# A change to a kernel

A Trainium2 kernel in Tile. Each change is traced through the code before it is run; then its result is given, and at the end why.

## The inputs

From the reference program:

~~~python
kernel_name = 'mk_prb_d1_jaxref_r8_d39e0a'
_drawn_inputs = setup_inputs
def setup_inputs(seed: int=0):
    np.random.seed(seed)
    _w = jnp.asarray
    def _L0_attn_setup():
        import jax, jax.numpy as jnp
        import numpy as np
        NUM_BUCKETS = 63
        def _rp_bucket(N):
            rel = jnp.arange(N)[None, :] - jnp.arange(N)[:, None]
            half = NUM_BUCKETS // 2
            return (jnp.clip(rel, -half, half) + half).astype(jnp.int32)
        key = jax.random.key(seed)
        ks = jax.random.split(key, 7)
        B, N, C, H = (4, 128, 128, 16)
        hd = C // H
        g = lambda k, shp, sc: jax.random.normal(k, shp, jnp.float32) * sc
        return {'x': g(ks[0], (B, N, C), 1.0), 'w_qkv': g(ks[1], (3 * C, C), C ** (-0.5)), 'w_proj': g(ks[2], (C, C), C ** (-0.5)), 'b_proj': jnp.zeros((C,), jnp.float32), 'rpe_q_table': g(ks[3], (H, hd, NUM_BUCKETS), 0.02), 'rpe_k_table': g(ks[4], (H, hd, NUM_BUCKETS), 0.02), 'rpe_v_table': g(ks[5], (H, NUM_BUCKETS, hd), 0.02)}
    _L0_attn_in = _L0_attn_setup()
    def _L0_ffn_setup():
        import jax, jax.numpy as jnp
        import numpy as np
        E = 64
        K = 6
        CAP = 64
        ROUTE_SCALE = 1.0
        key = jax.random.key(seed)
        ks = jax.random.split(key, 9)
        B, S, D, I = (2, 128, 128, 88)
        SI = 2 * I
        s = 0.02
        return {'x': jax.random.normal(ks[0], (B, S, D), jnp.float32), 'gate_w': jax.random.normal(ks[1], (E, D), jnp.float32) * s, 'gate_b': jnp.zeros((E,), jnp.float32), 'w1': jax.random.normal(ks[2], (E, I, D), jnp.float32) * s, 'w2': jax.random.normal(ks[3], (E, D, I), jnp.float32) * s, 'w3': jax.random.normal(ks[4], (E, I, D), jnp.float32) * s, 'ws1': jax.random.normal(ks[5], (SI, D), jnp.float32) * s, 'ws2': jax.random.normal(ks[6], (D, SI), jnp.float32) * s, 'ws3': jax.random.normal(ks[7], (SI, D), jnp.float32) * s}
    _L0_ffn_in = _L0_ffn_setup()
    _d = {'L0_attn_x': _L0_attn_in['x'], 'L0_attn_w_qkv': _L0_attn_in['w_qkv'], 'L0_attn_w_proj': _L0_attn_in['w_proj'], 'L0_attn_b_proj': _L0_attn_in['b_proj'], 'L0_attn_rpe_q_table': _L0_attn_in['rpe_q_table'], 'L0_attn_rpe_k_table': _L0_attn_in['rpe_k_table'], 'L0_attn_rpe_v_table': _L0_attn_in['rpe_v_table'], 'L0_ffn_gate_w': _L0_ffn_in['gate_w'], 'L0_ffn_gate_b': _L0_ffn_in['gate_b'], 'L0_ffn_w1': _L0_ffn_in['w1'], 'L0_ffn_w2': _L0_ffn_in['w2'], 'L0_ffn_w3': _L0_ffn_in['w3'], 'L0_ffn_ws1': _L0_ffn_in['ws1'], 'L0_ffn_ws2': _L0_ffn_in['ws2'], 'L0_ffn_ws3': _L0_ffn_in['ws3']}
    _x0 = _d['L0_attn_x']
    _d['L0_attn_x'] = jax.random.normal(jax.random.fold_in(jax.random.key(seed), 1), (4, 1024, 128), dtype=_x0.dtype)
    del _x0
    return _d
def setup_inputs(seed=0):
    import zlib
    import numpy as np
    out = dict(_drawn_inputs(seed))
    spreads = {'L0_attn_b_proj': (0.0, 0.367), 'L0_ffn_gate_b': (0.0, 0.8)}
    factors = {'L0_attn_rpe_q_table': 39.96,
     'L0_attn_rpe_k_table': 64.0,
     'L0_attn_rpe_v_table': 16.493,
     'L0_ffn_gate_w': 8.0,
     'L0_ffn_w1': 8.0,
     'L0_ffn_w2': 8.0,
     'L0_ffn_w3': 8.0,
     'L0_ffn_ws1': 8.0,
     'L0_ffn_ws2': 8.0,
     'L0_ffn_ws3': 8.0}
    for name, (base, spread) in spreads.items():
        noise = np.random.default_rng([zlib.crc32(name.encode()), seed]).standard_normal(out[name].shape)
        drawn = base * np.exp(spread * noise) if base else spread * noise
        out[name] = jnp.asarray(drawn.astype(out[name].dtype))
    for name, factor in factors.items():
        out[name] = (out[name] * factor).astype(out[name].dtype)
    return out
~~~

## The kernel

This version passes the check below. Parts that the changes do not touch are left out, as marked.

~~~python
from contextlib import ExitStack
import numpy as np
import concourse.bass as bass
import concourse.tile as tile
from concourse import mybir
from concourse._compat import with_exitstack
F32 = mybir.dt.float32
I32 = mybir.dt.int32
AF = mybir.ActivationFunctionType
ALU = mybir.AluOpType
AX = mybir.AxisListType
P = 128
B, N, C = 4, 1024, 128
T = B * N
H, HD = 16, 8
PAD = 32
NP = N + 2 * PAD
SCALE = HD ** -0.5
EXT = 191
NEG = -1.0e30
E, TOPK, CAP, FI, SI = 64, 6, 64, 88, 176
UNITS = 16
SLOTS = 32
@with_exitstack
def attention_moe_kernel(ctx: ExitStack, tc: tile.TileContext, ins: dict, out: bass.AP):
    nc = tc.nc
    pe, act, dve, pool = nc.tensor, nc.scalar, nc.vector, nc.gpsimd
    ctx.enter_context(tc.manual_schedule(engines={mybir.EngineType.PE}))
    def mm(o, lhsT, rhs, start, stop=True):
        pe.matmul(o, lhsT, rhs, start=start, stop=stop, skip_group_check=True)
    def flip(o, in_, start):
# ... lines 32 to 41 stand in the diff
        eng.dma_start(t, src)
        return t
    xacc = cp.tile([P, T // P, C], F32, name="xacc")
    x_t = ins["x"].rearrange("(n p) c -> p n c", p=P)
    for b in range(B):
        (nc.sync if b % 2 == 0 else nc.scalar).dma_start(xacc[:, 8 * b : 8 * b + 8, :], x_t[:, 8 * b : 8 * b + 8, :])
# ... lines 48 to 60 stand in the diff
    wv = load("w_v", nc.sync)
    wp = load("w_proj", nc.sync)
    rv_ul = cp.tile([P, 2, 4, 36], F32, name="rv_ul")
    nc.sync.dma_start(rv_ul.rearrange("p a g r -> p (a g r)"), ins["rv_ul"].partition_broadcast(P))
    b_proj = cp.tile([P, C], F32, name="b_proj")
# ... lines 66 to 79 stand in the diff
            selv = sel.rearrange("p (h r) -> p h r", r=32)
            for r, s in cols:
# ... lines 82 to 88 stand in the diff
    s_d = nc.dram_tensor("s_rows", (2, 4, N), F32).ap()
    r_d = nc.dram_tensor("r_rows", (2, 4, N), F32).ap()
    def rows_of(d, b):
        return d[N * b : N * b + N, :].rearrange("(n p) c -> p n c", p=P)
    xnT = cp.tile([P, B, NP], F32, name="xnT")
    pool.memset(xnT[:, :, 0:PAD], 0.0)
    pool.memset(xnT[:, :, PAD + N : NP], 0.0)
    def layer_norm(b):
        mv = wk.tile([P, 8, 2], F32, tag="mv", name=f"mv{b}")
        for t in range(8):
            st = wk.tile([P, 6], F32, tag="st", name=f"st{b}_{t}", bufs=4)
            dve.bn_stats(st, xacc[:, 8 * b + t, :])
            dve.bn_aggr(mv[:, t, :], st)
        rstd = wk.tile([P, 8], F32, tag="rstd", name=f"rstd{b}")
# ... lines 103 to 109 stand in the diff
            flip(px[:, t // 4, 128 * (t % 4) : 128 * (t % 4) + 128], xn, t % 4 == 0)
        xv = xacc[:, 8 * b : 8 * b + 8, :]
        pool.tensor_tensor(xv, xv, b_proj.unsqueeze(1).to_broadcast([P, 8, C]), ALU.add)
        nc.sync.dma_start(rows_of(xs_d, b)[:, :, 0:C], xr)
        act.copy(xnT[:, b, PAD : PAD + N], px.rearrange("p c i -> p (c i)"))
    gather_i = cp.tile([CAP, E], I32, name="gather_i")
    scatter_i = cp.tile([CAP, E], I32, name="scatter_i")
    def zero_rows():
        zero = wk.tile([P, 8, C], F32, tag="o", name="zero", bufs=2)
        pool.memset(zero, 0.0)
        nc.sync.dma_start(xs_d[T : T + 1, :], zero.rearrange("p n c -> p (n c)")[0:1, 0 : C + E])
        for b in range(B):
# ... lines 122 to 131 stand in the diff
        dve.tensor_tensor(sc, lg, red[:, 0].unsqueeze(2).to_broadcast([P, 8, E]), ALU.subtract)
        act.activation(sc, sc, AF.Exp)
        yield
        dve.tensor_reduce(red[:, 1], sc, axis=AX.X, op=ALU.add)
        dve.reciprocal(red[:, 1], red[:, 1])
        dve.tensor_tensor(sc, sc, red[:, 1].unsqueeze(2).to_broadcast([P, 8, E]), ALU.mult)
        nc.sync.dma_start(rows_of(xs_d, b)[:, :, C : C + E], sc)
        bi = rp.tile([P, 8, E], F32, tag="bi", name=f"bi{b}")
        mr = rp.tile([P, 8, E], F32, tag="mr", name=f"mr{b}")
        dve.tensor_tensor(bi, sc, gb.unsqueeze(1).to_broadcast([P, 8, E]), ALU.add)
        for k in range(TOPK):
            yield
            dve.reduce_max(red[:, 0], bi, axis=AX.X)
            dve.tensor_tensor(mr, bi, red[:, 0].unsqueeze(2).to_broadcast([P, 8, E]), ALU.is_equal)
            dve.tensor_tensor(mr, mr, back.unsqueeze(1).to_broadcast([P, 8, E]), ALU.mult)
# ... lines 147 to 153 left out
        pk = psum(f"pkey{b}")
        for t in range(8):
            mm(pk[kr, t // 4, 128 * (t % 4) : 128 * (t % 4) + 128], mr[:, t, :], ident, t % 4 == 0)
        act.copy(key[kr, N * (b % 2) : N * (b % 2) + N], pk[kr].rearrange("p c i -> p (c i)"))
        yield
    def slots(rp, key, slot_c):
        part = rp.tile([P, CAP], F32, name="part")
        both = rp.tile([E, 2, CAP], F32, name="both")
        first = rp.tile([E, CAP], F32, name="first")
        for k in range(CAP // 8):
            dve.max(part[:, 8 * k : 8 * k + 8], key)
            dve.match_replace(key, part[:, 8 * k : 8 * k + 8], key, 0.0)
            yield
        for k in range(2):
            nc.sync.dma_start(both[:, k, :], part[E * k : E * k + E, :])
        yield
        flat = both.rearrange("e k c -> e (k c)")
# ... lines 171 to 182 stand in the diff
        yield
    def routing_setup(rp):
        gw = load("gate_w", nc.sync, p=rp)
        gb = rp.tile([P, E], F32, name="gb")
        nc.sync.dma_start(gb, ins["gate_b"].partition_broadcast(P))
        back = rp.tile([P, E], F32, name="back")
        nc.sync.dma_start(back, ins["back"].partition_broadcast(P))
        tok_val = load("tok_val", nc.sync, p=rp)
        slot_c = load("slot_c", nc.sync, p=rp)
        key = rp.tile([P, T // 2], F32, name="key")
        return key, gw, gb, back, tok_val, slot_c
# ... lines 194 to 200 stand in the diff
    def load_experts(mp, q):
        es = slice(4 * q, 4 * q + 4)
        w1 = mp.tile([C, 4, FI], F32, tag="w1", name=f"w1_{q}")
        w3 = mp.tile([C, 4, FI], F32, tag="w3", name=f"w3_{q}")
        w2 = mp.tile([FI, 4, C], F32, tag="w2", name=f"w2_{q}")
        nc.sync.dma_start(w1, ins["w1"][:, es, :])
        nc.sync.dma_start(w3, ins["w3"][:, es, :])
        nc.sync.dma_start(w2, ins["w2"][:, es, :])
        xg = mp.tile([CAP, 4, C + E], F32, tag="xg", name=f"xg{q}")
        for e in range(4):
            pool.indirect_dma_start(
                out=xg[:, e, :], out_offset=None, in_=xs_d[:, :],
                in_offset=bass.IndirectOffsetOnAxis(ap=gather_i[:, 4 * q + e : 4 * q + e + 1], axis=0),
# ... lines 214 to 239 stand in the diff
                in_=yw[:, e, :], in_offset=None, compute_op=ALU.add,
            )
        yield
    def shared(mp, k):
        b, c = divmod(k, 2)
        xc = xnT[:, b, PAD + 512 * c : PAD + 512 * c + 512]
        zs = wk.tile([FI, 2, 512], F32, tag="zs", name=f"zs{k}", bufs=1)
        for f in range(2):
# ... lines 248 to 277 stand in the diff
        nc.sync.dma_start(wt, bass.AP(ins["rv_ext"].tensor, 4 * hg * EXT * HD, [[HD, P], [EXT * HD, 4], [1, 512]]))
        return wt
    one9 = cp.tile([P, 288], F32, name="one9")
    nc.scalar.dma_start(one9, ins["one9"].partition_broadcast(P))
    v0s = []
    for k in range(2):
        v0 = cp.tile([P, 2, 4, 32], F32, name=f"v0_{k}")
        pool.memset(v0, 0.0)
        v0s.append(v0)
    def project(u, U):
        hg, b = divmod(u, B)
# ... lines 289 to 310 stand in the diff
            mm(pv[:, t // 8, 36 * (t % 8) : 36 * (t % 8) + 36], xnT[:, b, 64 * t : 64 * t + 128], wvg, t % 8 == 0)
        for m in range(8):
            o = 288 + 36 * (m % 4)
            mm(pv[:, m // 4, o : o + 36], xnT[:, b, PAD + 128 * m : PAD + 128 * m + 128], wvg, False)
        vn = wk.tile([P, 16, 36], F32, tag="vn", name=f"vn{u}")
        vf = wk.tile([P, 2, 8, 36], F32, tag="vf", name=f"vf{u}")
        dve.tensor_tensor(vn.rearrange("p (c n) r -> p c (n r)", c=2), pv[:, :, 0:288],
                          one9.unsqueeze(1).to_broadcast([P, 2, 288]), ALU.add)
        v0 = v0s[u % 2]
        for a in range(2):
            far = pv[:, :, 288:432].rearrange("p c (n r) -> p c n r", r=36)
            rv = rv_ul[:, a, hg, :]
# ... lines 323 to 398 stand in the diff
            for e in range(2):
                flip(pt[:, e, 128 * n4 : 128 * n4 + 128], U.nt[p, c][:, e, 128 * n4 : 128 * n4 + 128], True)
# ... lines 401 to 457 stand in the diff
        k0 = 128 * m
        first = m == 0
        for a, i0, i1 in ((0, 0, k0 + 64), (1, k0 + 64, N)):
            s, t = max(i0, lo), min(i1, hi)
            if s >= t:
                continue
            for p in range(2):
                for e, h in heads(p):
                    v = U.v0[:, a, h, :] if m == 0 else U.vf[:, a, m, 9 * h : 9 * h + 9]
                    w = 32 if m == 0 else 9
                    mm(U.acc[32 * h : 32 * h + w, s - lo : t - lo], v, et[p][:, e, s - lo : t - lo], first)
            first = False
    def near_exp(u, U, c):
        for p in range(2):
            mb = wk.tile([P, 2, 512], F32, tag="mb", name=f"mb{u}_{p}_{c}", bufs=1)
            d = m_d[u % 2]
            nc.sync.dma_start(mb, bass.AP(d.tensor, (u % 2) * 4 * N + 2 * p * N + 512 * c, [[0, P], [N, 2], [1, 512]]))
            nt = U.nt[p, c]
# ... lines 476 to 496 stand in the diff
        nc.sync.dma_start(s_d[k], o.rearrange("(h r) i -> h r i", r=32)[:, 8, :])
        rs = wk.tile([P, 32], F32, tag="rs", name=f"rs{u}")
# ... lines 499 to 512 stand in the diff
            mm(pp[:, t // 4, 128 * (t % 4) : 128 * (t % 4) + 128], o[:, 128 * t : 128 * t + 128], wp[:, hg, :], t % 4 == 0)
        xv = xacc[:, 8 * b : 8 * b + 8, :].rearrange("p n c -> p (n c)")
        dve.tensor_tensor(xv, xv, pp.rearrange("p c i -> p (c i)"), ALU.add)
        yield
    route_ctx = ExitStack()
    rp = route_ctx.enter_context(tc.tile_pool(name="route", bufs=1))
    layer_norm(0)
    routing = routing_setup(rp)
    units = [Unit() for _ in range(UNITS)]
    tabs, wts = {0: score_tables(0)}, {}
    mp = None
    loaded = {}
    def side(u):
        if u < 0:
            zero_rows()
            for b in range(1, B):
                layer_norm(b)
                yield
        elif u < 4:
            yield from route(u, rp, *routing)
            if u == 3:
                yield from slots(rp, routing[0], routing[5])
        k = u - 5
        if 3 < u < 12:
            for q in (2 * k + 2, 2 * k + 3):
                loaded[q] = load_experts(mp, q)
        if 0 <= k < 8:
            for q in (2 * k, 2 * k + 1):
                yield from experts(mp, q, *loaded.pop(q))
            yield from shared(mp, k)
    def woven(*lists):
        done, at = [0] * len(lists), [0] * len(lists)
        while True:
            left = [j for j in range(len(lists)) if at[j] < len(lists[j])]
            if not left:
                return
            j = min(left, key=lambda j: done[j])
            width, emit = lists[j][at[j]]
# ... lines 551 to 615 stand in the diff
            project(u + 2, units[u + 2])
            if (u + 2) % B == 0:
                tabs[(u + 2) // B] = score_tables((u + 2) // B)
        if V and (u + 1) % B == 0:
            wts[(u + 1) // B] = value_table((u + 1) // B)
    project(0, units[0])
    for u in range(-1, UNITS):
        period(u)
        if u == 3:
            route_ctx.close()
            mp = ctx.enter_context(tc.tile_pool(name="moe", bufs=2))
    for _ in finish(UNITS - 1, units[UNITS - 1]):
# ... lines 628 to 634 stand in the diff
def constants():
    f = np.float32
    p = np.arange(P)
    d = {"ident": np.eye(P, dtype=f)}
    h8, d8 = p // HD, p % HD
    sel = np.zeros((P, 512), f)
    sel[p, 32 * h8 + d8] = 1.0
# ... lines 642 to 662 stand in the diff
    d["slot_c"] = np.arange(CAP, dtype=f)[:, None]
    return d
def layouts(a):
    d = {}
    d["x"] = a["L0_attn_x"].reshape(T, C)
    w = a["L0_attn_w_qkv"]
    d["w_q"], d["w_k"] = w[0:C], w[C : 2 * C]
    d["w_v"] = np.pad(w[2 * C :].T.reshape(C, H, HD), ((0, 0), (0, 0), (0, 1))).reshape(C, H * 9)
    wp = a["L0_attn_w_proj"].T.reshape(4, 4, HD, C)
    d["w_proj"] = np.pad(wp, ((0, 0), (0, 0), (0, 24), (0, 0))).reshape(4, P, C).transpose(1, 0, 2)
    d["b_proj"] = a["L0_attn_b_proj"]
    rq, rk, rv = (a[f"L0_attn_rpe_{n}_table"] for n in "qkv")
    d["tab_ends"] = np.stack([rk[:, :, 0], rk[:, :, 62], rq[:, :, 0], rq[:, :, 62]], -1).reshape(P, 4)
    ext = (EXT - 63) // 2
# ... lines 677 to 701 left out
~~~

## The check

Each version is built for the chip and then run in the instruction-level simulator with its race detector on. The run must end, and the outputs must be finite and agree with the reference within bounds. A version can fail by a data race, a semaphore race, a deadlock, NaN or inf, wrong values, a read of memory that it has not written, or a refusal by the build. The simulator fills memory that was never written with NaN and refuses most reads of bytes that still belong to an earlier tile. Tile gives a tile its slot at its first write; tiles of one tag take their slots in the order in which the code first writes them, while other ready work may be reordered; a deadlock over slots is found when the kernel is built.

## Change 1, to the kernel above

~~~diff
--- before.py
+++ after.py
@@ -32,10 +32,13 @@
         pe.matmul(o, in_, ident, start=start, stop=True, is_transpose=True, skip_group_check=True)
     cp = ctx.enter_context(tc.tile_pool(name="const", bufs=1))
     wk = ctx.enter_context(tc.tile_pool(name="work", bufs=2))
-    ps = ctx.enter_context(tc.tile_pool(name="ps", bufs=3, space=bass.MemoryType.PSUM))
-    pacc = ctx.enter_context(tc.tile_pool(name="acc", bufs=2, space=bass.MemoryType.PSUM))
+    ps2 = ctx.enter_context(tc.tile_pool(name="ps2", bufs=2, space=bass.MemoryType.PSUM))
+    ps1 = ctx.enter_context(tc.tile_pool(name="ps1", bufs=3, space=bass.MemoryType.PSUM))
+    pacc = ctx.enter_context(tc.tile_pool(name="acc", bufs=1, space=bass.MemoryType.PSUM))
     def psum(name):
-        return ps.tile([P, 2, 512], F32, tag="ps", name=name)
+        return ps2.tile([P, 2, 512], F32, tag="ps2", name=name)
+    def bank(name):
+        return ps1.tile([P, 512], F32, tag="ps1", name=name)
     def load(name, eng, src=None, shape=None, p=None):
         src = ins[name] if src is None else src
         t = (p or cp).tile(list(src.shape) if shape is None else shape, F32, tag=name, name=name)
@@ -48,13 +51,10 @@
     ident = load("ident", nc.scalar)
     eps = cp.tile([P, 1], F32, name="eps")
     dve.memset(eps, 1e-5)
-    rep_sel = load("rep_sel", nc.scalar)
     mask_q = load("mask_q", nc.scalar)
     mask_k = load("mask_k", nc.scalar)
-    mask_s = load("mask_s", nc.scalar)
     s_sel = load("s_sel", nc.scalar)
     scl_u = load("scl_u", nc.scalar)
-    ck = load("ck", nc.scalar)
     pat_u = load("pat_u", nc.scalar)
     pat_l = load("pat_l", nc.scalar)
     pat_k = load("pat_k", nc.scalar)
@@ -66,14 +66,16 @@
     nc.sync.dma_start(b_proj, ins["b_proj"].partition_broadcast(P))
     wq = cp.tile([P, 512], F32, name="wq")
     wkk = cp.tile([P, 512], F32, name="wkk")
+    wqr = cp.tile([P, 512], F32, name="wqr")
+    wkr = cp.tile([P, 512], F32, name="wkr")
     with tc.tile_pool(name="setup", bufs=1) as sp:
         bm = load("head_mask", nc.sync, p=sp)
         tabs = load("tab_ends", nc.sync, p=sp)
         diff = sp.tile([P, 1], F32, name="diff")
         dve.tensor_sub(diff, tabs[:, 0:1], tabs[:, 1:2])
-        for name, w_sb, cols in (
-            ("q", wq, ((9, tabs[:, 1:2]), (11, diff))),
-            ("k", wkk, ((10, tabs[:, 2:3]), (12, tabs[:, 3:4]))),
+        for name, w_sb, w_rep, cols in (
+            ("q", wq, wqr, ((9, tabs[:, 1:2]), (11, diff))),
+            ("k", wkk, wkr, ((10, tabs[:, 2:3]), (12, tabs[:, 3:4]))),
         ):
             w_nat = load("w_" + name, nc.sync, p=sp)
             sel = load("sel_" + name, nc.scalar, p=sp)
@@ -82,7 +84,10 @@
                 dve.tensor_scalar(selv[:, :, r], bm, s, SCALE, ALU.mult, ALU.mult)
             pw = psum("p_w" + name)
             mm(pw[:, 0, :], w_nat, sel, True)
+            rep = load("rep_" + name, nc.scalar, p=sp)
+            mm(pw[:, 1, :], w_nat, rep, True)
             dve.tensor_copy(w_sb, pw[:, 0, :])
+            act.copy(w_rep, pw[:, 1, :])
     xs_d = nc.dram_tensor("xs_rows", (T + 1, C + E), F32).ap()
     y_d = nc.dram_tensor("y_rows", (T + CAP, C), F32).ap()
     m_d = nc.dram_tensor("m_rows", (2, 4, N), F32).ap()
@@ -103,7 +108,7 @@
         act.activation(rstd, mv[:, :, 1], AF.Sqrt, bias=eps)
         dve.reciprocal(rstd, rstd)
         px = psum(f"pxT{b}")
-        xr = wk.tile([P, 8, C], F32, tag="et", name=f"xr{b}", bufs=3)
+        xr = wk.tile([P, 8, C], F32, tag="et", name=f"xr{b}", bufs=4)
         for t in range(8):
             xn = xr[:, t, :]
             dve.tensor_scalar(xn, xacc[:, 8 * b + t, :], mv[:, t, 0:1], rstd[:, t : t + 1], ALU.subtract, ALU.mult)
@@ -122,10 +127,10 @@
             nc.sync.dma_start(rows_of(y_d, b), zero)
         nc.sync.dma_start(y_d[T : T + CAP, :], zero[0:CAP, 0, :])
     def route(b, rp, key, gw, gb, back, tok_val, slot_c):
-        pg = psum(f"pg{b}")
+        pg = bank(f"pg{b}")
         for t in range(8):
-            mm(pg[:, 0, E * t : E * t + E], xnT[:, b, PAD + 128 * t : PAD + 128 * t + 128], gw, t == 0)
-        lg = pg[:, 0, :].rearrange("p (t e) -> p t e", e=E)
+            mm(pg[:, E * t : E * t + E], xnT[:, b, PAD + 128 * t : PAD + 128 * t + 128], gw, t == 0)
+        lg = pg.rearrange("p (t e) -> p t e", e=E)
         sc = rp.tile([P, 8, E], F32, tag="sc", name=f"sc{b}")
         red = rp.tile([P, 2, 8], F32, tag="red", name=f"red{b}", bufs=2)
         dve.reduce_max(red[:, 0], lg, axis=AX.X)
@@ -171,12 +176,12 @@
         for k in range(CAP // 8):
             dve.max(first[:, 8 * k : 8 * k + 8], flat)
             dve.match_replace(flat, first[:, 8 * k : 8 * k + 8], flat, 0.0)
-        pf = psum("pfirst")
-        mm(pf[0:CAP, 0, 0:E], first, ident[0:E, 0:E], True)
+        pf = bank("pfirst")
+        mm(pf[0:CAP, 0:E], first, ident[0:E, 0:E], True)
         tok = rp.tile([CAP, E], F32, name="tok")
         miss = rp.tile([CAP, E], F32, name="miss")
-        dve.tensor_scalar(tok, pf[0:CAP, 0, 0:E], -1.0, float(T), ALU.mult, ALU.add)
-        dve.tensor_scalar(miss, pf[0:CAP, 0, 0:E], 0.0, slot_c, ALU.is_equal, ALU.mult)
+        dve.tensor_scalar(tok, pf[0:CAP, 0:E], -1.0, float(T), ALU.mult, ALU.add)
+        dve.tensor_scalar(miss, pf[0:CAP, 0:E], 0.0, slot_c, ALU.is_equal, ALU.mult)
         dve.tensor_copy(gather_i, tok)
         dve.tensor_tensor(miss, miss, tok, ALU.add)
         dve.tensor_copy(scatter_i, miss)
@@ -194,7 +199,7 @@
     ws1 = load("ws1", nc.sync)
     ws3 = load("ws3", nc.sync)
     ws2 = load("ws2", nc.sync)
-    def silu_mul(mp, o, h1, h3, shape, tag):
+    def silu_mul(o, h1, h3):
         act.activation(o, h1, AF.Tanh, scale=0.5)
         dve.scalar_tensor_tensor(o, o, 1.0, h1, ALU.add, ALU.mult)
         dve.scalar_tensor_tensor(o, o, 0.5, h3, ALU.mult, ALU.mult)
@@ -214,26 +219,26 @@
             )
         return w1, w3, w2, xg
     def experts(mp, q, w1, w3, w2, xg):
-        px = psum(f"pxg{q}")
+        px = bank(f"pxg{q}")
         for e in range(4):
-            mm(px[:, 0, CAP * e : CAP * e + CAP], xg[:, e, 0:C], ident[0:CAP, 0:CAP], e == 0)
+            mm(px[:, CAP * e : CAP * e + CAP], xg[:, e, 0:C], ident[0:CAP, 0:CAP], e == 0)
         xgT = mp.tile([C, 4 * CAP], F32, tag="xgT", name=f"xgT{q}", bufs=1)
-        dve.tensor_copy(xgT, px[:, 0, 0 : 4 * CAP])
-        yield
-        ph = psum(f"ph{q}")
+        dve.tensor_copy(xgT, px[:, 0 : 4 * CAP])
+        yield
+        ph = bank(f"ph{q}").rearrange("p (k x) -> p k x", k=2)
         for k, w in ((0, w1), (1, w3)):
             for e in range(4):
-                mm(ph[0:FI, k, CAP * e : CAP * e + CAP], w[:, e, :], xgT[:, CAP * e : CAP * e + CAP], e == 0)
+                mm(ph[0:FI, k, CAP * e : CAP * e + CAP], w[:, e, :], xgT[:, CAP * e : CAP * e + CAP], e == 0 and k == 0)
         hs = mp.tile([FI, 4 * CAP], F32, tag="hs", name=f"hs{q}", bufs=1)
-        silu_mul(mp, hs, ph[0:FI, 0, 0 : 4 * CAP], ph[0:FI, 1, 0 : 4 * CAP], None, None)
-        yield
-        py = psum(f"py{q}")
+        silu_mul(hs, ph[0:FI, 0, :], ph[0:FI, 1, :])
+        yield
+        py = bank(f"py{q}")
         yw = mp.tile([CAP, 4, C], F32, tag="yw", name=f"yw{q}", bufs=1)
         for e in range(4):
-            mm(py[0:CAP, 0, C * e : C * e + C], hs[:, CAP * e : CAP * e + CAP], w2[:, e, :], e == 0)
+            mm(py[0:CAP, C * e : C * e + C], hs[:, CAP * e : CAP * e + CAP], w2[:, e, :], e == 0)
         x = C + 4 * q
         for e in range(4):
-            dve.tensor_scalar_mul(yw[:, e, :], py[0:CAP, 0, C * e : C * e + C], xg[:, e, x + e : x + e + 1])
+            dve.tensor_scalar_mul(yw[:, e, :], py[0:CAP, C * e : C * e + C], xg[:, e, x + e : x + e + 1])
         for e in range(4):
             pool.indirect_dma_start(
                 out=y_d[:, :], out_offset=bass.IndirectOffsetOnAxis(ap=scatter_i[:, 4 * q + e : 4 * q + e + 1], axis=0),
@@ -248,30 +253,29 @@
             pz = psum(f"pz{k}_{f}")
             for j, w in enumerate((ws1, ws3)):
                 mm(pz[0:FI, j, :], w[:, FI * f : FI * f + FI], xc, True)
-            silu_mul(mp, zs[:, f, :], pz[0:FI, 0, :], pz[0:FI, 1, :], None, None)
+            silu_mul(zs[:, f, :], pz[0:FI, 0, :], pz[0:FI, 1, :])
             yield
-        po = psum(f"pzo{k}")
+        po = bank(f"pzo{k}")
         for t in range(4):
             for f in range(2):
-                mm(po[:, 0, C * t : C * t + C], zs[:, f, C * t : C * t + C], ws2[:, f, :], t == 0 and f == 0)
+                mm(po[:, C * t : C * t + C], zs[:, f, C * t : C * t + C], ws2[:, f, :], t == 0 and f == 0)
         xv = xacc[:, 8 * b + 4 * c : 8 * b + 4 * c + 4, :].rearrange("p n c -> p (n c)")
-        dve.tensor_tensor(xv, xv, po[:, 0, :], ALU.add)
+        dve.tensor_tensor(xv, xv, po, ALU.add)
         yield
     class Unit:
         pass
     def heads(p):
         return ((e, 2 * p + e) for e in range(2))
     def score_tables(hg):
-        t1 = wk.tile([P, 2, 184], F32, tag="t1", name=f"t1_{hg}", bufs=1)
-        t2 = wk.tile([P, 2, 184], F32, tag="t2", name=f"t2_{hg}", bufs=1)
+        t1 = wk.tile([P, 188], F32, tag="t1", name=f"t1_{hg}", bufs=1)
+        t2 = wk.tile([P, 188], F32, tag="t2", name=f"t2_{hg}", bufs=1)
         for t, src in ((t1, ins["rk_ext"]), (t2, ins["rq_ext"])):
-            for p in range(2):
-                for e in range(2):
-                    for r in range(8):
-                        nc.sync.dma_start(
-                            t[64 * e + 8 * r : 64 * e + 8 * r + 8, p, :],
-                            bass.AP(src.tensor, (4 * hg + 2 * p + e) * HD * EXT + r, [[EXT, HD], [1, 184]]),
-                        )
+            for h in range(4):
+                for r in range(4):
+                    nc.sync.dma_start(
+                        t[32 * h + 8 * r : 32 * h + 8 * r + 8, :],
+                        bass.AP(src.tensor, (4 * hg + h) * HD * EXT + r, [[EXT, HD], [1, 188]]),
+                    )
         return t1, t2
     def value_table(hg):
         wt = wk.tile([P, 4, 512], F32, tag="wt", name=f"wt_{hg}", bufs=1)
@@ -289,22 +293,27 @@
         qu = wk.tile([P, N], F32, tag="qu", name=f"qu{u}")
         ql = wk.tile([P, N], F32, tag="ql", name=f"ql{u}")
         kf = wk.tile([P, NP], F32, tag="kf", name=f"kf{u}")
-        kn = wk.tile([P, N], F32, tag="kn", name=f"kn{u}")
-        pool.memset(kf[:, 0:PAD], 0.0)
-        pool.memset(kf[:, PAD + N : NP], 0.0)
-        pq = psum(f"pq{u}")
-        for c in range(2):
-            mm(pq[:, c, :], wq[:, 128 * hg : 128 * hg + 128], xnT[:, b, PAD + 512 * c : PAD + 512 * c + 512], True)
-        by = lambda t: t.rearrange("p (n i) -> p n i", i=P)
-        pqv = pq.rearrange("p c (n i) -> p (c n) i", i=P)
-        dve.scalar_tensor_tensor(by(qu), pqv, scl_u, pat_u.unsqueeze(1).to_broadcast([P, 8, P]), ALU.mult, ALU.add)
-        dve.tensor_tensor(by(ql), pqv, pat_l.unsqueeze(1).to_broadcast([P, 8, P]), ALU.add)
-        pk = psum(f"pk{u}")
-        for c in range(2):
-            mm(pk[:, c, :], wkk[:, 128 * hg : 128 * hg + 128], xnT[:, b, PAD + 512 * c : PAD + 512 * c + 512], True)
-        act.activation(kf[:, PAD : PAD + N], pk.rearrange("p c i -> p (c i)"), AF.Identity, bias=ck)
-        pkv = pk.rearrange("p c (n i) -> p (c n) i", i=P)
-        dve.tensor_tensor(by(kn), pkv, pat_k.unsqueeze(1).to_broadcast([P, 8, P]), ALU.add)
+        qm = wk.tile([P, N], F32, tag="qm", name=f"qm{u}", bufs=1)
+        km = wk.tile([P, NP], F32, tag="km", name=f"km{u}", bufs=1)
+        for t in (kf, km):
+            pool.memset(t[:, 0:PAD], 0.0)
+            pool.memset(t[:, PAD + N : NP], 0.0)
+        def rows(name, w):
+            p = psum(f"{name}{u}")
+            for c in range(2):
+                mm(p[:, c, :], w[:, 128 * hg : 128 * hg + 128], xnT[:, b, PAD + 512 * c : PAD + 512 * c + 512], True)
+            return lambda x: p.rearrange("p c (n x) -> p (c n) x", x=x)
+        by = lambda t, x: t.rearrange("p (n x) -> p n x", x=x)
+        bc = lambda m, n, x: m.unsqueeze(2).to_broadcast([P, n, x])
+        pq = rows("pq", wq)
+        dve.scalar_tensor_tensor(by(qu, 64), pq(64), scl_u, bc(pat_u, 16, 64), ALU.mult, ALU.add)
+        dve.tensor_tensor(by(ql, 64), pq(64), bc(pat_l, 16, 64), ALU.add)
+        pk = rows("pk", wkk)
+        dve.tensor_tensor(by(kf[:, PAD : PAD + N], 32), pk(32), bc(pat_k, 32, 32), ALU.add)
+        pk = rows("prk", wkr)
+        dve.tensor_tensor(by(km[:, PAD : PAD + N], 4), pk(4), mask_k.unsqueeze(1).to_broadcast([P, 256, 4]), ALU.mult)
+        pq = rows("prq", wqr)
+        dve.tensor_tensor(by(qm, 4), pq(4), mask_q.unsqueeze(1).to_broadcast([P, 256, 4]), ALU.mult)
         pv = psum(f"pv{u}")
         wvg = wv[:, 36 * hg : 36 * hg + 36]
         for t in range(16):
@@ -323,76 +332,50 @@
             dve.tensor_tensor(vf[:, a].rearrange("p (c n) r -> p c n r", c=2), far,
                               rv.unsqueeze(1).unsqueeze(1).to_broadcast([P, 2, 4, 36]), ALU.add)
             pool.tensor_copy(v0[:, a, :, 0:9], vf[:, a, 0, :].rearrange("p (h r) -> p h r", r=9))
-        U.qu, U.ql, U.kf, U.kn, U.vn, U.vf, U.v0 = qu, ql, kf, kn, vn, vf, v0
+        U.qu, U.ql, U.kf, U.qm, U.km, U.vn, U.vf, U.v0 = qu, ql, kf, qm, km, vn, vf, v0
         U.mx = wk.tile([P, 3, 4, 8], F32, tag="mx", name=f"mx{u}")
         U.nt = {}
     def near_scores(u, U, tabs):
         t1, t2 = tabs
-        qm, km = [], []
-        pr = [psum(f"prq{u}_{p}") for p in range(2)]
+        kb = [wk.tile([P, 2, 8, P], F32, tag=f"kb{p}", name=f"kb{u}_{p}", bufs=1) for p in range(2)]
+        for gh in range(2):
+            pkb = [psum(f"pkb{u}_{p}_{gh}") for p in range(2)]
+            for g16 in range(16):
+                g = 16 * gh + g16
+                for par in range(2):
+                    for h in range(4):
+                        r = slice(32 * h, 32 * h + 32)
+                        kv = U.km[r, 64 * par : 64 * par + N].rearrange("p (n w) -> p n w", w=128)[:, :, 4 * g : 4 * g + 4]
+                        ov = pkb[h // 2][64 * par : 64 * par + 64, h % 2, :].rearrange("p (n w) -> p n w", w=64)
+                        mm(ov[:, :, 4 * g16 : 4 * g16 + 4], t2[r, 124 - 4 * g : 188 - 4 * g], kv, g16 == 0)
+            for p in range(2):
+                act.copy(kb[p][:, :, :, 64 * gh : 64 * gh + 64], pkb[p].rearrange("p e (n w) -> p e n w", w=64))
+            yield
+        tiles = lambda t, c: t[:, 512 * c : 512 * c + 512].rearrange("p (t i) -> p t i", i=64)
         for c in range(2):
+            pn = [psum(f"pn{u}_{p}_{c}") for p in range(2)]
+            for n4 in range(4):
+                for h in range(4):
+                    flip(pn[h // 2][:, h % 2, 128 * n4 : 128 * n4 + 128], kb[h // 2][:, h % 2, 4 * c + n4, :], n4 == 0)
+            for g in range(16):
+                for h in range(4):
+                    r = slice(32 * h, 32 * h + 32)
+                    mm(tiles(pn[h // 2][:, h % 2, :], 0)[:, :, 4 * g : 4 * g + 4], t1[r, 60 - 4 * g : 188 - 4 * g],
+                       tiles(U.qm[r, :], c)[:, :, 4 * g : 4 * g + 4], False)
+            for t in range(8):
+                i0 = 512 * c + 64 * t
+                for h in range(4):
+                    r = slice(32 * h, 32 * h + HD)
+                    mm(pn[h // 2][:, h % 2, 64 * t : 64 * t + 64], U.kf[r, i0 : i0 + 128], U.ql[r, i0 : i0 + 64], False)
             for p in range(2):
-                r = slice(64 * p, 64 * p + 64)
-                mm(pr[p][:, c, :], rep_sel[r, :], U.ql[r, 512 * c : 512 * c + 512], True)
-        for p in range(2):
-            t = wk.tile([P, N], F32, tag="qm", name=f"qm{u}_{p}")
-            dve.tensor_tensor(t.rearrange("p (n r) -> p n r", r=8), pr[p].rearrange("p c (n r) -> p (c n) r", r=8),
-                              mask_q.unsqueeze(1).to_broadcast([P, 128, 8]), ALU.mult)
-            qm.append(t)
-        yield
-        pr = [psum(f"prk{u}_{p}") for p in range(2)]
-        for c in range(2):
-            for p in range(2):
-                r = slice(64 * p, 64 * p + 64)
-                mm(pr[p][:, c, :], rep_sel[r, :], U.kf[r, PAD + 512 * c : PAD + 512 * c + 512], True)
-        for p in range(2):
-            t = wk.tile([P, NP], F32, tag="km", name=f"km{u}_{p}")
-            pool.memset(t[:, 0:PAD], 0.0)
-            pool.memset(t[:, PAD + N : NP], 0.0)
-            dve.tensor_tensor(t[:, PAD : PAD + N].rearrange("p (n r) -> p n r", r=8),
-                              pr[p].rearrange("p c (n r) -> p (c n) r", r=8),
-                              mask_k.unsqueeze(1).to_broadcast([P, 128, 8]), ALU.mult)
-            km.append(t)
-        yield
-        for p in range(2):
-            kb = wk.tile([P, 2, 8, P], F32, tag="kb", name=f"kb{u}_{p}", bufs=1)
-            for gh in range(2):
-                pkb = psum(f"pkb{u}_{p}_{gh}")
-                for g8 in range(8):
-                    g = 8 * gh + g8
-                    for e in range(2):
-                        r = slice(64 * e, 64 * e + 64)
-                        for par in range(2):
-                            kv = km[p][r, 64 * par : 64 * par + N].rearrange("p (n w) -> p n w", w=128)[:, :, 8 * g : 8 * g + 8]
-                            ov = pkb[64 * par : 64 * par + 64, e, :].rearrange("p (n w) -> p n w", w=64)[:, :, 8 * g8 : 8 * g8 + 8]
-                            mm(ov, t2[r, p, 120 - 8 * g : 184 - 8 * g], kv, g8 == 0)
-                act.copy(kb[:, :, :, 64 * gh : 64 * gh + 64], pkb.rearrange("p e (n w) -> p e n w", w=64))
-                yield
-            for c in range(2):
-                pn = psum(f"pn{u}_{p}_{c}")
-                for n4 in range(4):
-                    n = 4 * c + n4
-                    for e in range(2):
-                        flip(pn[:, e, 128 * n4 : 128 * n4 + 128], kb[:, e, n, :], n4 == 0)
-                for g in range(8):
-                    for e in range(2):
-                        r = slice(64 * e, 64 * e + 64)
-                        qv = qm[p][r, 512 * c : 512 * c + 512].rearrange("p (t i) -> p t i", i=64)[:, :, 8 * g : 8 * g + 8]
-                        ov = pn[:, e, :].rearrange("p (t i) -> p t i", i=64)[:, :, 8 * g : 8 * g + 8]
-                        mm(ov, t1[r, p, 56 - 8 * g : 184 - 8 * g], qv, False)
-                for t in range(8):
-                    i0 = 512 * c + 64 * t
-                    for e, h in heads(p):
-                        r = slice(32 * h, 32 * h + HD)
-                        mm(pn[:, e, 64 * t : 64 * t + 64], U.kf[r, i0 : i0 + 128], U.ql[r, i0 : i0 + 64], False)
                 nt = wk.tile([P, 2, 512], F32, tag="nt", name=f"nt{u}_{p}_{c}", bufs=6)
-                dve.tensor_copy(nt, pn)
+                (act.copy if p else dve.tensor_copy)(nt, pn[p])
                 if c == 0:
                     pool.memset(nt[0:32, :, 0:64], NEG)
                 else:
                     pool.memset(nt[96:128, :, 448:512], NEG)
                 U.nt[p, c] = nt
-                yield
+            yield
     def near_max(u, U, p, c):
         pt = psum(f"pt{u}_{p}_{c}")
         for n4 in range(4):
@@ -401,57 +384,49 @@
         dve.reduce_max(U.mx[:, 2, 2 * p : 2 * p + 2, 4 * c : 4 * c + 4],
                        pt.rearrange("p e (n w) -> p e n w", w=128), axis=AX.X)
     def far_max(u, U, n, p, half):
-        base = 128 * n
-        a, z = max(0, base - 32), min(N, base + 160)
-        w = (64 + a + N - z) // 2
+        base, w = 128 * n, (N - 64) // 2
         parts = []
-        for r0, lhs, k0, k1 in ((0, U.qu, base + 96, min(N, base + 160)), (64, U.ql, a, base + 32)):
-            for o in range(0, 64, k1 - k0):
-                parts.append((o, k1 - k0, r0, 64, lhs, k0))
-        for o, lhs, k0, k1 in ((64, U.ql, 0, a), (64 + a, U.qu, z, N)):
-            for lo, hi in ((0, w), (w, 2 * w)):
-                s, t = max(o, lo), min(o + k1 - k0, hi)
-                if s < t:
-                    parts.append((s, t - s, 0, 128, lhs, k0 + s - o))
-        parts = [x for x in parts if half * w <= x[0] < half * w + w]
-        p1 = psum(f"p1_{u}_{n}_{p}_{half}")
-        def emit(o, width, r0, rows, lhs, k0):
+        for o, lhs, k0, k1 in ((0, U.ql, 0, base + 32), (base + 32, U.qu, base + 96, N)):
+            s, t = max(o, half * w), min(o + k1 - k0, half * w + w)
+            if s < t:
+                parts.append((s - half * w, t - s, lhs, k0 + s - o))
+        p1 = [bank(f"p1_{u}_{n}_{p}_{half}_{e}") for e in range(2)]
+        def emit(o, width, lhs, k0):
             for e, h in heads(p):
                 r = slice(32 * h, 32 * h + 32)
-                mm(p1[r0 : r0 + rows, e, o : o + width], lhs[r, base + r0 : base + r0 + rows],
-                   U.kf[r, PAD + k0 : PAD + k0 + width], True)
+                mm(p1[e][:, o : o + width], lhs[r, base : base + 128], U.kf[r, PAD + k0 : PAD + k0 + width], True)
         def read():
-            dve.reduce_max(U.mx[:, half, 2 * p : 2 * p + 2, n], p1[:, :, 0:w], axis=AX.X)
-        return [(x[1], lambda x=x: emit(x[0] - half * w, *x[1:])) for x in parts], read
+            for e, h in heads(p):
+                dve.reduce_max(U.mx[:, half, h, n : n + 1], p1[e][:, 0:w], axis=AX.X)
+        return [(x[1], lambda x=x: emit(*x)) for x in parts], read
     def max_rows(u, U):
         ng = wk.tile([P, 32], F32, tag="ng", name=f"ng{u}")
         dve.tensor_reduce(ng, U.mx.rearrange("p k h n -> p (h n) k"), axis=AX.X, op=ALU.max, negate=True)
-        pm = psum(f"pm{u}")
-        mm(pm[0:32, 0, 0:128], ng, ident, True)
+        pm = bank(f"pm{u}")
+        mm(pm[0:32, 0:128], ng, ident, True)
         ms = wk.tile([32, P], F32, tag="ms", name=f"ms{u}")
-        act.copy(ms, pm[0:32, 0, 0:128])
+        act.copy(ms, pm[0:32, 0:128])
         d = m_d[u % 2]
         nc.sync.dma_start(d.rearrange("h (n i) -> (h n) i", i=P), ms)
         for q in (U.qu, U.ql):
             nc.sync.dma_start(q.rearrange("(h r) i -> h r i", r=32)[:, 8, :], d)
-    def far_exp(u, U, c, m, p):
+    def far_exp(u, U, c, m, p, slot):
         lo, hi = 512 * c, 512 * c + 512
         k0 = 128 * m
         parts = []
-        for q, k, i0, i1 in ((U.qu, U.kf[:, PAD:], 0, k0 - 64), (U.qu, U.kn, k0 - 64, k0 + 64),
-                             (U.ql, U.kn, k0 + 64, k0 + 192), (U.ql, U.kf[:, PAD:], k0 + 192, N)):
-            s, t = max(i0, lo, 0), min(i1, hi, N)
+        for q, i0, i1 in ((U.qu, 0, k0 + 64), (U.ql, k0 + 64, N)):
+            s, t = max(i0, lo), min(i1, hi)
             if s < t:
-                parts.append((s, t, q, k))
+                parts.append((s, t, q))
         p2 = psum(f"p2_{u}_{c}_{m}_{p}")
-        et = wk.tile([P, 2, 512], F32, tag="et", name=f"et{u}_{c}_{m}_{p}", bufs=3)
-        def emit(s, t, q, k):
+        et = wk.tile([P, 2, 512], F32, tag="et", name=f"et{u}_{c}_{m}_{p}", bufs=4)
+        def emit(s, t, q):
             for e, h in heads(p):
                 r = slice(32 * h, 32 * h + 32)
-                mm(p2[:, e, s - lo : t - lo], k[r, k0 : k0 + 128], q[r, s:t], True)
+                mm(p2[:, e, s - lo : t - lo], U.kf[r, PAD + k0 : PAD + k0 + 128], q[r, s:t], True)
         def read():
             act.activation(et, p2, AF.Exp)
-            U.et[p] = et
+            U.et[slot] = et
         return [(x[1] - x[0], lambda x=x: emit(*x)) for x in parts], read
     def far_values(u, U, c, m, et):
         lo, hi = 512 * c, 512 * c + 512
@@ -476,21 +451,20 @@
             pool.tensor_tensor(nt, nt, mb, ALU.add)
             act.activation(nt, nt, AF.Exp)
     def near_values(u, U, c, wt):
-        pS = psum(f"pS{u}_{c}")
+        pS = bank(f"pS{u}_{c}")
         for g in range(16):
             for h in range(4):
                 en = U.nt[h // 2, c][:, h % 2, :].rearrange("p (t i) -> p t i", i=64)[:, :, 4 * g : 4 * g + 4]
-                ov = pS[32 * h : 32 * h + 32, 0, :].rearrange("p (t i) -> p t i", i=64)[:, :, 4 * g : 4 * g + 4]
+                ov = pS[32 * h : 32 * h + 32, :].rearrange("p (t i) -> p t i", i=64)[:, :, 4 * g : 4 * g + 4]
                 mm(ov, wt[:, h, 480 - 32 * g : 512 - 32 * g], en, g == 0)
         sm = wk.tile([P, 512], F32, tag="sm", name=f"sm{u}_{c}", bufs=1)
-        dve.tensor_tensor(sm.rearrange("p (n r) -> p n r", r=4), pS[:, 0, :].rearrange("p (n r) -> p n r", r=4),
-                          mask_s.unsqueeze(1).to_broadcast([P, 128, 4]), ALU.mult)
+        dve.tensor_tensor(sm.rearrange("p (n r) -> p n r", r=4), pS.rearrange("p (n r) -> p n r", r=4),
+                          mask_q.unsqueeze(1).to_broadcast([P, 128, 4]), ALU.mult)
         for t in range(8):
             for h in range(4):
                 mm(U.acc[32 * h : 32 * h + 9, 64 * t : 64 * t + 64], U.vn[:, 8 * c + t, 9 * h : 9 * h + 9],
                    U.nt[h // 2, c][:, h % 2, 64 * t : 64 * t + 64], False)
         mm(U.acc, s_sel, sm, False)
-        act.copy(U.o[:, 512 * c : 512 * c + 512], U.acc)
     def finish(u, U):
         hg, b = divmod(u, B)
         o, k = U.o, u % 2
@@ -499,14 +473,12 @@
         flat = lambda d: d.rearrange("h (q x) -> (h q) x", x=32)
         nc.sync.dma_start(rs, flat(s_d[k]))
         yield
-        yield
         dve.reciprocal(rs, rs)
         nc.sync.dma_start(flat(r_d[k]), rs)
         rb = wk.tile([P, N], F32, tag="rb", name=f"rb{u}", bufs=1)
         nc.sync.dma_start(rb, bass.AP(r_d.tensor, k * 4 * N, [[N, 4], [0, 32], [1, N]]))
         yield
         pool.tensor_tensor(o, o, rb, ALU.mult)
-        yield
         yield
         pp = psum(f"pp{u}")
         for t in range(8):
@@ -551,65 +523,62 @@
             emit()
             done[j] += width
             at[j] += 1
-    def attention_steps(u):
-        if u > 0:
-            yield from finish(u - 1, units[u - 1])
-        if u + 1 < UNITS:
-            V = units[u + 1]
-            yield from near_scores(u + 1, V, tabs[(u + 1) // B])
-            for p in range(2):
-                for c in range(2):
-                    near_max(u + 1, V, p, c)
-                    yield
     def period(u):
         U = units[u] if u >= 0 else None
         V = units[u + 1] if u + 1 < UNITS else None
+        far = [(n, half, p) for n in range(8) for half in range(2) for p in range(2)]
+        done = finish(u - 1, units[u - 1]) if u > 0 else iter(())
+        near = near_scores(u + 1, V, tabs[(u + 1) // B]) if V else iter(())
+        other = side(u)
+        maxima = iter([(p, c) for c in range(2) for p in range(2)] if V else [])
+        plan = {0: "f", 2: "n", 3: "f", 5: "n", 7: "f", 9: "n", 11: "f", 13: "m", 15: "m", 20: "n", 24: "m", 26: "m"}
         if U:
-            U.acc, U.et = None, {}
+            U.et = {}
             U.o = wk.tile([P, N], F32, tag="o", name=f"o{u}", bufs=2)
-        streams = [list_steps for list_steps in (attention_steps(u), side(u))]
-        n_steps = [24, 14]
-        credit = [0.0, 0.0]
-        far = [(n, p, half) for n in range(8) for half in range(2) for p in range(2)]
-        ready = []
+        def values(j):
+            c, m = divmod(j, 8)
+            if m == 0:
+                U.acc = pacc.tile([P, 512], F32, tag="acc", name=f"acc{u}_{c}")
+            far_values(u, U, c, m, (U.et.pop(2 * j), U.et.pop(2 * j + 1)))
+        def leave(c):
+            act.copy(U.o[:, 512 * c : 512 * c + 512], U.acc)
         for k in range(SLOTS):
             lists, reads = [], []
             if U:
                 c, m, p = k // 16, (k // 2) % 8, k % 2
-                x, r = far_exp(u, U, c, m, p)
+                x, r = far_exp(u, U, c, m, p, k)
                 lists.append(x)
                 reads.append(r)
-            if V:
-                n, p, half = far[k]
-                x, r = far_max(u + 1, V, n, 1 - p, half)
-                lists.append(x)
-                reads.append(r)
+            if V and (U or k % 2 == 0):
+                for n, half, p in far[k : k + 1] if U else far[k : k + 2]:
+                    x, r = far_max(u + 1, V, n, 1 - p, half)
+                    lists.append(x)
+                    reads.append(r)
             woven(*lists)
             for r in reads:
                 r()
-            if U and k == 4:
-                near_exp(u, U, 0)
-            if U and k == 20:
-                near_exp(u, U, 1)
-            if U and k % 2 == 1:
-                ready.append((c, m, dict(U.et)))
-            if U and k % 2 == 0 and ready or (U and k == SLOTS - 1):
-                todo = ready if k == SLOTS - 1 else ready[:1]
-                for c_, m_, et in todo:
-                    if m_ == 0:
-                        U.acc = pacc.tile([P, 512], F32, tag="acc", name=f"acc{u}_{c_}")
-                    far_values(u, U, c_, m_, et)
-                    if m_ == 7:
-                        near_values(u, U, c_, wts[u // B])
-                ready = ready[len(todo):]
-            for j, s in enumerate(streams):
-                credit[j] += n_steps[j] / (SLOTS - 2)
-                while credit[j] >= 1:
-                    credit[j] -= 1
-                    next(s, None)
-        for s in streams:
-            for _ in s:
-                pass
+            if U:
+                if k in (4, 20):
+                    near_exp(u, U, k // 16)
+                if k % 2 == 1 and k > 2:
+                    values((k - 3) // 2)
+                if k == 17:
+                    near_values(u, U, 0, wts[u // B])
+                    leave(0)
+            step = plan.get(k)
+            if step is None:
+                next(other, None)
+            elif step == "m":
+                for p, c in [next(maxima, None)] if V else []:
+                    near_max(u + 1, V, p, c)
+            else:
+                next(done if step == "f" else near, None)
+        for _ in other:
+            pass
+        if U:
+            near_values(u, U, 1, wts[u // B])
+            values(15)
+            leave(1)
         if V:
             max_rows(u + 1, V)
         if u + 2 < UNITS:
@@ -628,7 +597,7 @@
         pass
     for b in range(B):
         xv = xacc[:, 8 * b : 8 * b + 8, :]
-        y = wk.tile([P, 8, C], F32, tag="et", name=f"y{b}", bufs=3)
+        y = wk.tile([P, 8, C], F32, tag="et", name=f"y{b}", bufs=4)
         nc.sync.dma_start(y, rows_of(y_d, b))
         pool.tensor_tensor(xv, xv, y, ALU.add)
         nc.sync.dma_start(rows_of(out, b), xv)
@@ -642,21 +611,20 @@
     d["sel_k"] = sel
     d["sel_q"] = sel * f(SCALE)
     d["head_mask"] = (h8[:, None] == np.arange(H)[None, :]).astype(f)
-    d["rep_sel"] = (((p[:, None] // 32) % 2 == p[None, :] // 64) & (p[:, None] % 32 == d8[None, :])).astype(f)
-    d["mask_q"] = (np.arange(8)[None, :] == 7 - (h8 % 8)[:, None]).astype(f)
+    rep = ((np.arange(512)[None, :] // 32 == h8[:, None]) & (np.arange(512)[None, :] % 8 == d8[:, None])).astype(f)
+    d["rep_k"] = rep
+    d["rep_q"] = rep * f(SCALE)
+    d["mask_q"] = (np.arange(4)[None, :] == 3 - (h8 % 4)[:, None]).astype(f)
     d["mask_k"] = d["mask_q"] * f(SCALE)
-    d["mask_s"] = (np.arange(4)[None, :] == 3 - (h8 % 4)[:, None]).astype(f)
     d["s_sel"] = ((p[:, None] // 32 == p[None, :] // 32) & (d8[:, None] == p[None, :] % 32)).astype(f)
     r = p % 32
     d["scl_u"] = (r != 11).astype(f)[:, None]
-    d["ck"] = np.isin(r, (8, 9, 11)).astype(f)[:, None]
-    i = np.arange(P)[None, :]
     r = r[:, None]
-    neg = f(NEG)
-    d["pat_u"] = ((r == 10) + neg * (((r == 13) & (i >= 64)) | ((r == 14) & (i < 64)))).astype(f)
-    d["pat_l"] = ((r == 12) + neg * (((r == 15) & (i >= 64)) | ((r == 16) & (i < 64)))).astype(f)
-    near = ((r == 13) & (i < 32)) | ((r == 14) & (i < 96)) | ((r == 15) & (i >= 32)) | ((r == 16) & (i >= 96))
-    d["pat_k"] = (np.isin(r, (8, 9, 11)) | near).astype(f)
+    tile_of = np.where(r - 13 == np.arange(16)[None, :], f(NEG), f(0.0))
+    d["pat_u"] = ((r == 10) + tile_of).astype(f)
+    d["pat_l"] = ((r == 12) + tile_of).astype(f)
+    o = np.arange(32)[None, :] - (2 * (r - 13) - 1)
+    d["pat_k"] = (np.isin(r, (8, 9, 11)) | ((r >= 13) & (r < 29) & (o >= 0) & (o < 4))).astype(f)
     d["tok_val"] = (T - (P * np.arange(T // P)[None, :] + p[:, None])).astype(f)
     d["one9"] = (np.arange(288) % 9 == 8).astype(f)
     d["back"] = E - np.arange(E, dtype=f)
~~~

### Trace

1. Hunks in order.
- Pools: `ps` (3 x 2 banks) and `acc` (2) become `ps2` (2 x 2 banks), `ps1` (3 x 1 bank) and `acc` (1).
- Constants `rep_sel`, `mask_s` and `ck` go. `wqr` and `wkr` arrive, built in `pw[:, 1, :]` from `rep_q`/`rep_k`.
- Tag `et` goes to 4 bufs.
- `route`, `slots`, `experts`, `shared`: one-bank tiles from `bank`. `ph` holds both products in one bank.
- `score_tables`: `[P, 188]`, four heads by four shifts.
- `project`: `kn` goes; `qm` and `km` are made here with bufs=1.
- `near_scores`: four heads at once, tags `kb0`/`kb1`, 16 groups of 4.
- `far_max`: two one-bank tiles per call, width 480. `far_exp`: two parts, result keyed by slot.
- `near_values`: one bank; the copy moves to `leave`. `finish`: fewer yields.
- `period`: fixed `plan`, and for u=-1 two `far_max` calls on even k.
- The tail and the host constants follow these shapes.

2. PSUM total: 2x2 + 3 + 1 = 8 banks of 2 KiB. It fits exactly.

3. SBUF growth. Gone: `kn` 8 KiB, old `qm` 8, old `km` 8.5, old `kb` 8, a total of 32.5 KiB. New: `qm` 4, `km` 4.25, `kb0`+`kb1` 16, `wqr`+`wkr` 4, one more `et` 4, a total of 32.25 KiB. The tables also shrink. The `rep_*` loads sit in the `setup` pool, which closes. No growth worth summing.

4. Setup: `mm(pw[:, 1, :], w_nat, rep, True)` starts the second bank by itself, and `act.copy(w_rep, pw[:, 1, :])` follows. The DVE copy reads bank 0 and the ScalarE copy bank 1, so they do not meet in one bank.

5. `ph`: `bank(...)` viewed as `(k x)`, k=2, gives 256 columns each. Only `e == 0 and k == 0` starts. The Trainium skill's PSUM page says `first_mm` clears the whole bank's bits for the quadrants written. The other seven matmuls find clear bits on disjoint columns and overwrite. Sound.

6. `project` shapes. `pq(64)` is `[P, 16, 64]` against `bc(pat_u, 16, 64)`, and `pat_u` is `[P, 16]` on the host. `pk(32)` is `[P, 32, 32]` against `pat_k` `[P, 32]`. `pq(4)` is `[P, 256, 4]` against `mask_q` `[P, 4]`. All agree. Each instruction has one PSUM tensor input.

7. Far masking by query tile. Row 13+j of `pat_u` is NEG on query tile j of 64. Row 13+j of `pat_k` is 1 where `0 <= n32 - (2j-1) < 4`, which is keys 64j-32 to 64j+95. That is the 128-key near window of tile j. For j=0 the window starts at -32 and n32 = 0, 1, 2 are set. For j=15, n32 = 29, 30, 31 are set. Rows 13 to 28 stay within 32. It closes.

8. `near_scores` slices. g=0 of `t2` reads 124:188, and g=15 reads 64:128. `t1` reads 60:188 at g=0 and 0:128 at g=15. The width of 188 holds both. Do row tiles share a bank? `pkb[h // 2][.., h % 2, :]` gives each head its own bank, and `pn` does the same per head.

9. `far_exp` and `values`. k=0 and 1 store U.et[0] and U.et[1]. k=3 calls `values(0)`, which pops 0 and 1 with tiles 0 to 3 live in 4 bufs. k=17 calls `values(7)`, then `near_values(0)`, then `leave(0)`. k=19 calls `values(8)`, which opens the second `acc` after the copy. k=31 calls `values(14)`, and the tail does `near_values(1)`, `values(15)`, `leave(1)`. The start happened at m=0, so this order only adds. One `acc` bank suffices.

10. `nt`, 6 bufs. Near steps fall at k = 2, 5, 9, 20. At k=9 there are four for U plus two for V. `near_values(0)` at k=17 frees two before k=20. Maxima at 13 and 15 read c=0, and those at 24 and 26 read c=1, all after they are written. `finish` has four steps left for the four "f" entries.

11. Bank pool `ps1`: how many one-bank tiles are open at once? With U present, `far[k : k + 1]` makes one call and two tiles, and 3 slots hold them. With u=-1, U is None, and at k=0 `far[k : k + 2]` gives (n=0, half=0, p=0) and (0, 0, 1). Each runs `p1 = [bank(...) for e in range(2)]`, so four tiles meet `bufs=3`. Does the weave finish the first pair before the second pair needs its second slot?

12. Parts for n=0, half=0: w = 480, base = 0. The first entry is o=0, keys 0:32, giving (0, 32). The second is o=32, keys 96:1024, clipped to (32, 448). Each list therefore holds two emits, of widths 32 and 448.

13. `woven`: done=[0,0], so j=0 and list 0 emits width 32. It writes tiles A0 and A1, which take slots 1 and 2. Now done=[32,0], so j=1 and list 1 emits its width 32. B0 takes slot 3, and B1 needs a fourth slot. It must wait for A0 to be released.

14. A0 is released after all its accessors: list 0's second emit (width 448) and then `reduce_max(..., p1[e][:, 0:w])`. That emit comes after B1's first matmul in the code. Can PE take it first? `tc.manual_schedule(engines={mybir.EngineType.PE})` takes PE out of the scheduler's reordering, so PE keeps code order. B1's matmul waits for A0's reader, that reader waits for a matmul behind B1 on the same queue, and the cycle closes. The inputs do not enter into it.

15. Could a slot be free otherwise? No other `bank` tile is open at u=-1, k=0, and three is the whole tag. The old code made one two-bank tile per call and one call per slot when U was None, so nothing there excuses this.

16. Weighing. Banks, tables, masks, accumulation order and `et` lifetimes close. The one fault is the four-tile demand on three `ps1` slots in the first period, woven so that the first pair is unfinished. It lies at the first slot of the first period and holds on every schedule that keeps PE order. The forecast is a slot deadlock found while the kernel is built.

Verdict before the run: it deadlocks (chance of passing: 4 in 100).

### Result

The version deadlocked.

~~~text
DeadlockException: Deadlock detected!
Tile km1_1254 (needed by I-1257, InstMemset from kernel.py::299) is waiting for a slot of tag 'km' of pool 'work' (bufs=1); all of that tag's slots are held by km0_261.
Tile kf2_2670 (needed by I-2673, InstMemset from kernel.py::299) is waiting for a slot of tag 'kf' of pool 'work' (bufs=2); all of that tag's slots are held by kf0_259, kf1_1252.
Tile p1_0_0_0_0_1_319 (needed by I-323, InstMatmult from kernel.py::30) is waiting for a slot of tag 'ps1' of pool 'ps1' (bufs=3); all of that tag's slots are held by p1_0_0_0_0_0_318, p1_0_0_1_0_0_316, p1_0_0_1_0_1_317.
Tile t1_1_5595 (needed by I-5597, InstDMACopy from kernel.py::275) is waiting for a slot of tag 't1' of pool 'work' (bufs=1); all of that tag's slots are held by t1_0_223.
Tile t2_1_5596 (needed by I-5613, InstDMACopy from kernel.py::275) is waiting for a slot of tag 't2' of pool 'work' (bufs=1); all of that tag's slots are held by t2_0_224.
Tile wt_1_7109 (needed by I-7110, InstDMACopy from kernel.py::282) is waiting for a slot of tag 'wt' of pool 'work' (bufs=1); all of that tag's slots are held by wt_0_1309.
If the tiles on a line above must be live at the same time, raise bufs= for their tag or give some of them another tag.
  line 666, in kernel: with tile.TileContext(nc) as tc:
~~~

## Trying a fix

Steps 11 to 14 found it: `p1_0_0_0_0_1` is step 13's B1, and the three `ps1` holders are A0, A1 and B0. The `km`, `kf`, `t1`, `t2` and `wt` waits are later tiles queued behind that stop. Eight PSUM banks leave no fourth slot; weave one call at a time.

~~~diff
--- before.py
+++ after.py
@@ -550,6 +550,6 @@
                 lists.append(x)
                 reads.append(r)
-            if V and (U or k % 2 == 0):
-                for n, half, p in far[k : k + 1] if U else far[k : k + 2]:
+            if V:
+                for n, half, p in far[k : k + 1]:
                     x, r = far_max(u + 1, V, n, 1 - p, half)
                     lists.append(x)
~~~

Each slot now opens two `ps1` tiles, and their reads come before the next pair, so three slots suffice. All 32 entries of `far` are still visited at u=-1, one per k. Bank and SBUF totals do not change. The later waits on `km`, `kf` and the tables have releasing users earlier in the code. The remaining risk is a wrong value or race in the new masks, tables or accumulation that the build failure hid; the recount finds none. Chance of passing: 88 in 100.

The patched version passed the check.

The run confirms that one `far_max` call per slot cures the slot deadlock for the check; the patched version was not run on a chip. It gives up the change's pair of woven calls at u=-1 on even k. Passing each call of the pair to `woven` alone and reading before the next would also hold two `ps1` tiles and keep the even-k pairing.

## Why change 1 failed

The rule that decides is that a slot comes free only after the last access to its tile. PE keeps code order under `manual_schedule`, so a matmul that waits for a slot must not stand ahead of one which that release needs. It comes from the printed `bufs` and `manual_schedule` lines and the stated slot rule. Before the change, each `far_max` call opened one two-bank tile of `ps`, and u=-1 made one call per slot.

On a chip. The build stops while the instructions are being ordered, so no program exists and nothing reaches a chip.

The trace in hindsight. The forecast of the trace was right. Steps 11 to 14 decided it and hold. Two earlier steps cut a range short: in `near_scores` the `pkb` loops form `g = 16 * gh + g16`, which runs to 31, so step 1's 16 groups fit only the `t1` loop and one `gh` half, and step 8 stops `t2` at g=15. At g=31 `t2` reads 0:64, so the width of 188 still holds and the verdict is untouched. The recounts hold: 8 PSUM banks, 32.5 against 32.25 KiB in step 3, and `values(7)` at k=17 in step 9. The patched version leaves the lines of steps 4 to 10 as they are, so its pass covers those closed suspicions under the simulator. Step 14 leaned on the printed `manual_schedule` line for PE order, and the message agrees with it.

To carry over. When a change splits a PSUM tile into several smaller ones and interleaves two producers on an engine kept in code order, count the tiles first written before the first reader can run, and compare that with the tag's bufs. Count the start-up period on its own where it issues more calls per slot than the steady one.
